# A change to a kernel

A Trainium2 kernel in raw Bass. Each change is traced through the code before it is run; then its result is given, and at the end why.

## The inputs

From the reference program:

~~~python
kernel_name = 'mk_gnn_resnorm_d4_gnn_r32_79ebe5'
~~~

The reference program's inputs, by name, type and shape:

~~~text
x: float32 [256, 768]
src: int32 [4352]
dst: int32 [4352]
L0_gnn_W1: float32 [768, 6144]
L0_gnn_a_src1: float32 [8, 768]
L0_gnn_a_dst1: float32 [8, 768]
L0_gnn_b1: float32 [6144]
L0_gnn_W2: float32 [6144, 768]
L0_gnn_a_src2: float32 [1, 768]
L0_gnn_a_dst2: float32 [1, 768]
L0_gnn_b2: float32 [768]
L1_gnn_W: float32 [768, 768]
L1_gnn_b: float32 [768]
L2_gnn_W1: float32 [768, 2048]
L2_gnn_att_src1: float32 [4, 512]
L2_gnn_att_dst1: float32 [4, 512]
L2_gnn_b1: float32 [2048]
L2_gnn_W2: float32 [2048, 768]
L2_gnn_att_src2: float32 [1, 768]
L2_gnn_att_dst2: float32 [1, 768]
L2_gnn_b2: float32 [768]
L3_gnn_W: float32 [64, 64]
L3_gnn_attn_l: float32 [1, 12, 64]
L3_gnn_attn_r: float32 [1, 12, 64]
L3_gnn_W_res: float32 [64, 64]
~~~

## The kernel

This version passes the check below. Parts that the changes do not touch are left out, as marked.

~~~python
from contextlib import ExitStack
import concourse.bass as bass
from concourse import mybir
F32 = mybir.dt.float32
F32R = mybir.dt.float32r
BF16 = mybir.dt.bfloat16
I32 = mybir.dt.int32
ALU = mybir.AluOpType
ACT = mybir.ActivationFunctionType
P = 128
BANK = 512
NEG_SLOPE = 0.2
# ... lines 13 to 15 left out
class GatLayer:
    def __init__(self, heads, width, att, head, pair, w1, w2, w2_used, w1_k, w2_k):
        self.heads, self.width = heads, width
        self.att, self.head, self.pair = att, head, pair
        self.w1, self.w2, self.w2_used = w1, w2, w2_used
        self.w1_k, self.w2_k = w1_k, w2_k
        self.blocks = width // P
        self.pairs = self.blocks // 2
def gnn_kernel(nc, x, src, dst,
# ... lines 25 to 28 left out
    N, D = x.shape
    T = N // P
    KD = D // P
    XP = KD // 2
    EC = src.shape[0] // P
    H0, C0 = l0_as1.shape
    H2, C2 = l2_as1.shape
    H3, C3 = l3_al.shape[1], l3_al.shape[2]
    assert T == 2 and KD % 2 == 0 and C0 == D and H3 * C3 == D and 2 * C3 == P and EC % 2 == 0
    KU = KD // 2
    UNIT = KU * D
    RING = T * D // N
    LEAD = EC % RING + RING
    L0 = GatLayer(H0, C0, att=0, head=0, pair=0, w1=0, w2=0, w2_used=0, w1_k=KU, w2_k=KU)
    L2 = GatLayer(H2, C2, att=H0 + 1, head=H0, pair=H0 * L0.pairs, w1=H0, w2=H0 + 1,
                  w2_used=2 * H0, w1_k=KU, w2_k=C2 // P // 2)
    HEAD_PIECES = {D: [(0, BANK), (BANK, D - BANK)], C2: [(0, C2)]}
    ACC_PIECES = [[(0, BANK), (BANK, D - BANK)], [(0, D - BANK), (D - BANK, BANK)]]
    with ExitStack() as ctx:
        def sb(name, shape, dt=F32):
            return ctx.enter_context(nc.sbuf_tensor(name, shape, dt))
        def sem(name):
            return ctx.enter_context(nc.semaphore(name))
        w_raw = sb("w_raw", [P, 4, UNIT])
        w_hi = sb("w_hi", [P, 4, UNIT], F32R)
        w_lo = sb("w_lo", [P, 4, UNIT], F32R)
        x_nat = sb("x_nat", [P, T, D])
        xb = sb("xb", [P, T, D])
        xt_hi = sb("xt_hi", [P, KD, N], F32R)
        xt_lo = sb("xt_lo", [P, KD, N], F32R)
        h_raw = sb("h_raw", [P, T, D])
        h_hi = sb("h_hi", [P, T, D], F32R)
        h_lo = sb("h_lo", [P, T, D], F32R)
        z = sb("z", [P, KD, N])
        z_pos = sb("z_pos", [P, 2, N])
        z_hi = sb("z_hi", [P, KD, N], F32R)
        z_lo = sb("z_lo", [P, KD, N], F32R)
        att_vec = sb("att_vec", [P, 2, D])
        product = sb("product", [P, 2, D], BF16)
        count = sb("count", [P, T, N])
        absent = sb("absent", [P, T, N])
        count_loop = sb("count_loop", [P, T, N])
        absent_loop = sb("absent_loop", [P, T, N])
        conv_t = sb("conv_t", [P, T, N])
# ... lines 73 to 75 left out
        logit = sb("logit", [P, T, N])
# ... lines 77 to 79 left out
        expd = sb("expd", [P, T, N])
        attn = sb("attn", [P, T, N])
        denom = sb("denom", [P, T])
        rdenom = sb("rdenom", [P, T])
        at_hi = sb("at_hi", [P, T, N], F32R)
        at_lo = sb("at_lo", [P, T, N], F32R)
# ... lines 86 to 97 left out
        zeros = sb("zeros", [P, P], F32R)
        iota_i = sb("iota_i", [P, N], I32)
        iota_b = sb("iota_b", [P, N], BF16)
        edge_i = sb("edge_i", [P, 2, EC], I32)
        edge_f = sb("edge_f", [P, 2, EC])
        degree = sb("degree", [P, T])
        dinv = sb("dinv", [P, T])
        w3 = sb("w3", [P, P])
        w3res = sb("w3res", [P, P])
        attn3_t = sb("attn3_t", [P, 2 * H3])
        w3_att = sb("w3_att", [P, KD, 4])
        onehot = h_raw[:, :, :].rearrange("p t d -> p (t d)").bitcast(BF16)[:, 0:RING * 2 * N]\
            .rearrange("p (c e n) -> p c e n", c=RING, e=2)
# ... lines 111 to 123 stand in the diff
        count_t = cut(T * N).rearrange("p (t n) -> p t n", t=T)
        exp3 = cut(2 * 2 * T * N).rearrange("p (b e t n) -> p b e t n", b=2, e=2, t=T)
        weight3 = cut(2 * T * N).rearrange("p (b t n) -> p b t n", b=2, t=T)
        discard3 = z[:, :, :].rearrange("p k n -> p (k n)").bitcast(BF16).rearrange("p (j n) -> p j n", n=N)
        sel3 = w_hi[0:2 * H3, 0, 0:H3 * P].rearrange("p (h n) -> p h n", h=H3)
        src_rows = w_hi[0:2 * H3, 1, 0:N]
        dst_rows = w_hi[0:2 * H3, 1, N:3 * N]
        src_parts = w_hi[:, 1, 3 * N:3 * N + T * 2 * H3].rearrange("p (t a h) -> p t a h", t=T, a=2)
        dst_parts = w_hi[:, 2, 0:T * 4 * H3].rearrange("p (t r a h) -> p t r a h", t=T, r=2, a=2)
        sel_col = sb("sel_col", [P, H3])
        score3 = sb("score3", [P, T, 2, H3])
        fifth3 = sb("fifth3", [P, T, 2, H3])
        top3 = sb("top3", [P, T, H3])
        neg_top3 = sb("neg_top3", [P, T, H3])
        neg_max3 = sb("neg_max3", [P, T, H3])
        shift3 = sb("shift3", [P, T, 2, H3])
        denom3 = sb("denom3", [P, T, H3])
        rdenom3 = sb("rdenom3", [P, T, H3])
        heads_ps = ctx.enter_context(nc.psum_tensor("heads_ps", [P, 4 * BANK], F32))
# ... lines 143 to 148 stand in the diff
        bias_landed = sem("bias_landed")
        vec_landed = sem("vec_landed")
        raw_landed = [sem(f"raw_landed{j}") for j in range(4)]
        split_hi = [sem(f"split_hi{j}") for j in range(4)]
        split_lo = [sem(f"split_lo{j}") for j in range(4)]
# ... lines 154 to 158 left out
        onehot_ready = sem("onehot_ready")
        onehot_used = sem("onehot_used")
        count_ready = sem("count_ready")
        degree_ready = sem("degree_ready")
        dinv_ready = sem("dinv_ready")
        conv_scaled = sem("conv_scaled")
        conv_turned = sem("conv_turned")
        conv_ready = sem("conv_ready")
        padded_turned = sem("padded_turned")
        padded_copied = sem("padded_copied")
        w3_scored = sem("w3_scored")
        w3_ready = sem("w3_ready")
# ... lines 171 to 174 left out
        h_done = sem("h_done")
# ... lines 176 to 196 left out
        z_ready = sem("z_ready")
        z_hi_ready = sem("z_hi_ready")
        z_lo_ready = sem("z_lo_ready")
        out_done = sem("out_done")
# ... lines 201 to 239 left out
        def pair_ps(ps, p):
            return ps[:, p * BANK:(p + 1) * BANK].rearrange("p (c n) -> p c n", c=2)
        def src_bank(p):
            return pair_ps(misc_ps, 0) if p == 0 else pair_ps(acc_ps, p % 3)
        def wide_ps(t, g):
            o = (2 * t + g) * BANK
            return heads_ps[:, o:o + KD // 2 * KC].rearrange("p (k n) -> p k n", k=KD // 2)
        def features_ps(t, g):
            return wide_ps(t, g)[:, :, 0:P].rearrange("p k (c n) -> p k c n", c=2)
        def sums_ps(t, g):
            o = (2 * t + g) * BANK
            return heads_ps[:, o:o + HG * (C3 + 1)].rearrange("p (h n) -> p h n", h=HG)
# ... lines 252 to 254 left out
        def _(sp):
            def load_first(L, w1, i):
                w = w1.rearrange("(k p) n -> p k n", p=P)
                for j in range(2):
                    if not (L is L0 and isinstance(i, int) and i == 0):
                        sp.wait_ge(split_lo[j], i + L.w1)
                    sp.dma_start(
                        w_raw[:, j, 0:L.w1_k * L.width].rearrange("p (k n) -> p k n", k=L.w1_k),
                        w[:, j * L.w1_k:(j + 1) * L.w1_k, bass.ds(i * L.width, L.width)],
                    ).then_inc(raw_landed[j], 16)
            def load_second(L, w2, i):
                w = w2.rearrange("(k p) n -> p k n", p=P)
                for j in range(2):
                    if not (L is L0 and isinstance(i, int) and i == 0):
                        sp.wait_ge(split_lo[2 + j], i + L.w2)
                    sp.dma_start(
                        w_raw[:, 2 + j, 0:L.w2_k * D].rearrange("p (k n) -> p k n", k=L.w2_k),
                        w[:, bass.ds(i * L.blocks + j * L.w2_k, L.w2_k), :],
                    ).then_inc(raw_landed[2 + j], 16)
            def load_vectors(L, a_src, a_dst, i):
                width = a_src.shape[1]
                if not (L is L0 and isinstance(i, int) and i == 0):
                    sp.wait_ge(scores_ready, i * 2 * T + 2 * T * L.att)
                for e, a in enumerate((a_src, a_dst)):
                    row = a[bass.ds(i, 1), :] if a.shape[0] > 1 else a[0:1, :]
                    sp.dma_start(att_vec[:, e, 0:width], row.broadcast_to([P, width]))\
                        .then_inc(vec_landed, 16)
            def load_vectors2(L, a_src, a_dst):
                sp.wait_ge(scores_ready, 2 * T * (L.att + L.heads))
                for e, a in enumerate((a_src, a_dst)):
                    sp.dma_start(att_vec[:, e, :], a[0:1, :].broadcast_to([P, D])).then_inc(vec_landed, 16)
# ... lines 286 to 296 left out
            sp.dma_start(padded[0:nb0, 0, :], l0_b1.rearrange("(a p) -> a p", p=P)).then_inc(padded_landed, 16)
            sp.dma_start(padded[0:nb2, 1, :], l2_b1.rearrange("(a p) -> a p", p=P)).then_inc(padded_landed, 16)
            for c in range(2):
                sp.dma_start(padded[0:C3, 2, c * C3:(c + 1) * C3], l3_w).then_inc(padded_landed, 16)
                sp.dma_start(padded[0:C3, 3, c * C3:(c + 1) * C3], l3_wres).then_inc(padded_landed, 16)
            sp.dma_start(padded[0:H3, 4, 0:C3], l3_al[0, :, :]).then_inc(padded_landed, 16)
            sp.dma_start(padded[H3:2 * H3, 4, 0:C3], l3_ar[0, :, :]).then_inc(padded_landed, 16)
# ... lines 304 to 307 left out
            with sp.Fori(1, L0.heads - 1) as i:
# ... lines 309 to 311 left out
            load_vectors(L0, l0_as1, l0_ad1, H0 - 1)
            load_first(L2, l2_w1, 0)
            load_second(L0, l0_w2, H0 - 1)
            load_vectors2(L0, l0_as2, l0_ad2)
            w = l1_w.rearrange("(k p) n -> p k n", p=P)
            for j in range(2):
                sp.wait_ge(split_lo[2 + j], H0)
                sp.dma_start(w_raw[:, 2 + j, :].rearrange("p (k n) -> p k n", k=KU),
                             w[:, j * KU:(j + 1) * KU, :]).then_inc(raw_landed[2 + j], 16)
# ... lines 321 to 325 left out
            with sp.Fori(1, L2.heads - 1) as i:
# ... lines 327 to 337 left out
        def _(act):
            act.dma_start(edge_i[:, 1, :], src.rearrange("(p c) -> p c", p=P)).then_inc(edges_landed, 16)
            def split_slot(j, use, size):
                act.wait_ge(raw_landed[j], 16 * use + 16)
                act.activation(w_hi[:, j, 0:size], w_raw[:, j, 0:size], ACT.Copy).then_inc(split_hi[j], 1)
            def first_slots(L, i):
                for j in range(2):
                    if not (L is L0 and isinstance(i, int) and i == 0):
                        act.wait_ge(h_done, T * (L.head + i))
                    split_slot(j, i + L.w1, L.w1_k * L.width)
            def second_slot(L, i, j):
                if L is L2 and isinstance(i, int) and i == 0:
                    act.wait_ge(out_done, T * 2)
                elif not (isinstance(i, int) and i == 0):
                    act.wait_ge(w2_used, i * 2 + (L.w2_used - 2 + j + 1))
                split_slot(2 + j, i + L.w2, L.w2_k * D)
            def xt_high(e):
                for p in range(XP):
                    act.wait_ge(xt_turned, XP * e + p + 1)
                    act.activation(xt_hi[:, 2 * p:2 * p + 2, :], pair_ps(acc_ps, p), ACT.Copy)\
# ... lines 358 to 363 left out
            def head(L, i, next_first):
                a = i + L.att
                first = L is L0 and isinstance(i, int) and i == 0
                last = isinstance(i, int) and i == L.heads - 1
                for t in range(T):
# ... lines 369 to 379 stand in the diff
                second_slot(L, i, 0)
                act.wait_ge(attn_turned, a + 1)
                act.activation(at_hi[:, :, :].rearrange("p s n -> p (s n)"), misc_ps[:, :], ACT.Copy)\
                    .then_inc(at_hi_ready, 1)
# ... lines 384 to 386 left out
                def elu_half(p):
                    g = i * L.pairs + (L.pair + p)
                    act.wait_ge(agg_done, g + 1)
                    if not first:
                        act.wait_ge(z_lo_ready, i * L.pairs + (L.pair + p + 1 - L.pairs))
                    for c in range(2):
                        k = 2 * p + c
                        act.activation(z[:, k, :], pair_ps(heads_ps, AGG_BANK[p])[:, c, :], ACT.Exp,
                                       bias=bias_now[:, 0, k:k + 1]).then_inc(elu_exp, 1)
                def z_high(p):
                    act.wait_ge(z_ready, i * L.pairs + (L.pair + p + 1))
                    act.activation(z_hi[:, 2 * p:2 * p + 2, :], z[:, 2 * p:2 * p + 2, :], ACT.Copy)\
                        .then_inc(z_hi_ready, 1)
                for p in range(L.pairs):
# ... lines 401 to 403 left out
                z_high(L.pairs - 1)
                if not last:
                    second_slot(L, i, 1)
            def second_attention(L, next_slots):
                a = L.att + L.heads
                act.wait_ge(h_lo_ready, L.head + L.heads)
                for t in range(T):
                    act.wait_ge(w2_used, t + (L.w2_used + 2 * L.heads - 1))
                    act.activation(h_raw[:, t, :], acc_ps[:, t * D:(t + 1) * D], ACT.Copy)\
                        .then_inc(h_copied, 1)
                for j in next_slots:
                    split_slot(j, H0, UNIT)
                exps(a)
                act.wait_ge(attn_turned, a + 1)
                act.activation(at_f32.rearrange("p s n -> p (s n)"), misc_ps[:, :], ACT.Copy)\
# ... lines 419 to 429 stand in the diff
            head(L0, L0.heads - 1, (L2, 0))
            second_attention(L0, [2, 3])
            xt_high(1)
            xt_high(2)
            head(L2, 0, (L2, 1))
            with act.Fori(1, L2.heads - 1) as i:
# ... lines 436 to 439 left out
            act.activation(count_t[:, :, :].rearrange("p t n -> p (t n)"), misc_ps[:, :], ACT.Copy)\
                .then_inc(count_t_ready, 1)
            for p in range(XP):
                act.wait_ge(xt_turned, XP * 3 + p + 1)
                act.activation(xt3[:, 2 * p:2 * p + 2, :], pair_ps(acc_ps, p), ACT.Copy).then_inc(xt3_ready, 1)
            act.wait_ge(src_turned, 1)
            act.activation(src_rows, misc_ps[0:2 * H3, 0:N], ACT.Copy).then_inc(src_rows_ready, 1)
            act.wait_ge(res3_done, 1)
            for t in range(T):
                act.activation(xb[:, t, :], acc_ps[:, t * D:(t + 1) * D], ACT.Copy).then_inc(res3_ready, 1)
            for t in range(T):
                for g in range(2):
                    act.activation(ft3[:, t, g * HG:(g + 1) * HG, 0:C3], features_ps(t, g), ACT.Copy)\
                        .then_inc(ft3_ready, 1)
            act.wait_ge(dst_turned, 1)
            act.activation(dst_rows, misc_ps[0:2 * H3, :], ACT.Copy).then_inc(dst_rows_ready, 1)
            for h in range(H3):
# ... lines 457 to 459 left out
                for s in range(T):
                    for e, by_src in enumerate((score3, fifth3)):
                        ins = act.activation(exp3[:, h % 2, e, s, :], pair_ps(acc_ps, h % 3)[:, e, :], ACT.Exp,
# ... lines 463 to 465 left out
        def _(pool):
            pool.memset(z[:, :, :], 0.0).then_inc(padded_zeroed, 1)
            pool.iota(iota_i[:, :], pattern=[[1, N]], base=0, channel_multiplier=0).then_inc(iota_ready, 1)
            pool.memset(ident[:, :], 0.0).then_inc(consts_zeroed, 1)
            pool.memset(ones[:, :], 1.0)
            pool.memset(zeros[:, :].bitcast(F32), 0.0)
            pool.memset(w3[:, :], 0.0)
            pool.memset(w3res[:, :], 0.0)
            pool.memset(w3_att[:, :, :], 0.0)
# ... lines 475 to 478 left out
            def low_slot(j, use, size):
                pool.wait_ge(split_hi[j], use + 1)
                pool.tensor_tensor(w_lo[:, j, 0:size], w_raw[:, j, 0:size], w_hi[:, j, 0:size].bitcast(F32),
                                   ALU.subtract).then_inc(split_lo[j], 1)
            def head(L, i, next_first):
                last = isinstance(i, int) and i == L.heads - 1
                if last:
                    low_slot(3, i + L.w2, L.w2_k * D)
                else:
                    Ln, n = next_first
                    low_slot(1, n + Ln.w1, Ln.w1_k * Ln.width)
                for p in range(L.pairs):
                    pool.wait_ge(z_hi_ready, i * L.pairs + (L.pair + p + 1))
                    ks = slice(2 * p, 2 * p + 2)
                    pool.tensor_tensor(z_lo[:, ks, :], z[:, ks, :], z_hi[:, ks, :].bitcast(F32),
                                       ALU.subtract).then_inc(z_lo_ready, 1)
                if not last:
                    low_slot(3, i + L.w2, L.w2_k * D)
                elif next_first is not None:
                    Ln, n = next_first
                    low_slot(1, n + Ln.w1, Ln.w1_k * Ln.width)
# ... lines 500 to 514 left out
            low_slot(0, 0, UNIT)
            pool.wait_ge(degree_ready, 1)
            pool.tensor_tensor(dinv[:, :], degree[:, :], minus_half[:, :], ALU.pow).then_inc(dinv_ready, 1)
# ... lines 518 to 520 left out
            with pool.Fori(1, L0.heads - 1) as i:
                head(L0, i, (L0, i + 1))
            head(L0, L0.heads - 1, (L2, 0))
            low_slot(3, H0, UNIT)
# ... lines 525 to 529 left out
            with pool.Fori(1, L2.heads - 1) as i:
# ... lines 531 to 533 left out
            pool.tensor_copy(w3_wide[:, :, 0:P], w3[:, :].rearrange("p (a n) -> p a n", a=1).broadcast_to([P, KD, P]))
            pool.tensor_copy(w3_wide[:, :, P:KC], w3_att[:, :, :]).then_inc(w3_widened, 1)
            pool.memset(ft3[:, :, :, C3:C3 + 1], 1.0)
            pool.tensor_tensor(sel_col[0:2 * H3, :], ident[0:2 * H3, 0:H3], ident[0:2 * H3, H3:2 * H3], ALU.add)\
                .then_inc(sel_col_ready, 1)
            pool.wait_ge(sel_col_ready, 1)
            pool.tensor_copy(sel3, sel_col[0:2 * H3, :].rearrange("p (h a) -> p h a", a=1)
                             .broadcast_to([2 * H3, H3, P])).then_inc(sel_ready, 1)
# ... lines 542 to 544 left out
        def _(dve):
            def low_slot(j, use, size):
                dve.wait_ge(split_hi[j], use + 1)
                dve.tensor_tensor(w_lo[:, j, 0:size], w_raw[:, j, 0:size], w_hi[:, j, 0:size].bitcast(F32),
                                  ALU.subtract).then_inc(split_lo[j], 1)
            def xt_low(e):
                for p in range(XP):
                    dve.wait_ge(xt_hi_ready, XP * e + p + 1)
                    ks = slice(2 * p, 2 * p + 2)
                    dve.tensor_tensor(xt_lo[:, ks, :], pair_ps(acc_ps, p), xt_hi[:, ks, :].bitcast(F32),
                                      ALU.subtract).then_inc(xt_lo_ready, 1)
            def attention(a, width, masks, low_h):
                counts, missing = masks
                dve.wait_ge(vec_landed, a * 32 + 32)
                for t in range(T):
                    dve.wait_ge(h_copied, a * T + t + 1)
                    for e, score in enumerate((score_src, score_dst)):
                        if t:
                            dve.wait_ge(scores_ready, a * 2 * T + e + 1)
                        dve.tensor_tensor_reduce(product[:, e, 0:width], h_raw[:, t, 0:width],
                                                 att_vec[:, e, 0:width], 1.0, 0.0, ALU.mult, ALU.add,
# ... lines 566 to 570 left out
                if low_h is not None:
# ... lines 572 to 574 left out
                for d in range(T):
                    ins = dve.tensor_tensor_reduce(logit[:, d, :], misc_ps[:, 0:N], missing[:, d, :], 1.0, -3e38,
# ... lines 577 to 587 left out
                    .then_inc(logit_ready, 1)
                for d in range(T):
                    dve.wait_ge(exp_ready, a * T + d + 1)
                    ins = dve.tensor_tensor_reduce(attn[:, d, :], expd[:, d, :], counts[:, d, :], 1.0, ATT_EPS,
                                                   ALU.mult, ALU.add, denom[:, d:d + 1])
# ... lines 593 to 598 stand in the diff
                nb = 0 if L is L0 else L0.heads * L0.blocks
                dve.tensor_copy(bias_now[:, :, 0:L.blocks], bias_col[:, :, bass.ds(i * L.blocks + nb, L.blocks)])\
                    .then_inc(bias_now_ready, 1)
                def low_h():
                    for t in range(T):
                        dve.wait_ge(h_hi_ready, (i + L.head) * T + t + 1)
                        if t == T - 1:
                            dve.wait_ge(scores_spread, a + 1)
# ... lines 607 to 612 stand in the diff
                    ins = dve.tensor_scalar(attn[:, d, :], attn[:, d, :], rdenom[:, d:d + 1], None, ALU.mult)
                ins.then_inc(attn_ready, 1)
                dve.wait_ge(at_hi_ready, i + (L.head + 1))
                dve.tensor_tensor(at_lo[:, :, :].rearrange("p s n -> p (s n)"), misc_ps[:, :],
                                  at_hi[:, :, :].rearrange("p s n -> p (s n)").bitcast(F32), ALU.subtract)\
                    .then_inc(at_lo_ready, 1)
                last = isinstance(i, int) and i == L.heads - 1
                if last:
                    low_slot(2, i + L.w2, L.w2_k * D)
                else:
                    Ln, n = next_first
                    low_slot(0, n + Ln.w1, Ln.w1_k * Ln.width)
                for p in range(L.pairs):
                    dve.wait_ge(elu_exp, i * (2 * L.pairs) + 2 * (L.pair + p + 1))
                    if p:
                        dve.wait_ge(z_ready, i * L.pairs + (L.pair + p))
                    for c in range(2):
                        k = 2 * p + c
                        ins = dve.tensor_scalar(z_pos[:, c, :], pair_ps(heads_ps, AGG_BANK[p])[:, c, :],
                                                bias_now[:, 1, k:k + 1], bias_now[:, 2, k:k + 1], ALU.max, ALU.add)
                    ins.then_inc(elu_pos, 1)
                    dve.wait_ge(elu_pos, i * L.pairs + (L.pair + p + 1))
                    ks = slice(2 * p, 2 * p + 2)
                    dve.scalar_tensor_tensor(z[:, ks, :], z[:, ks, :], 1.0, z_pos[:, :, :], ALU.min, ALU.add)\
                        .then_inc(z_ready, 1)
                if not last:
                    low_slot(2, i + L.w2, L.w2_k * D)
                elif next_first is not None:
                    Ln, n = next_first
                    low_slot(0, n + Ln.w1, Ln.w1_k * Ln.width)
            def layer_norm(l, sum_tile):
                for t in range(T):
                    if l < 3:
                        dve.wait_ge(out_done, T * l + t + 1)
                    sum_tile(t).then_inc(y_ready, 1)
                    dve.wait_ge(y_ready, T * l + t + 1)
                    for c in range(2):
                        ins = dve.bn_stats(stats[:, t, c, :], y[:, t, c * (D // 2):(c + 1) * (D // 2)])
# ... lines 651 to 653 left out
                        .then_inc(var_ready, 1)
                for t in range(T):
                    dve.wait_ge(rstd_ready, T * l + t + 1)
                    dve.tensor_scalar(x_nat[:, t, :], y[:, t, :], mean_var[:, t, 0:1], rstd[:, t:t + 1],
# ... lines 658 to 663 stand in the diff
                    return dve.scalar_tensor_tensor(y[:, t, :], heads_ps[:, 2 * t * BANK:2 * t * BANK + D],
                                                    rdenom[:, t:t + 1], xb[:, t, :], ALU.mult, ALU.add)
                layer_norm(l, attended)
            dve.wait_ge(iota_ready, 1)
# ... lines 668 to 671 left out
            def onehots(c, b):
                for e in range(2):
                    ins = dve.tensor_scalar(onehot[:, b, e, :], iota_b[:, :], edge_f[:, e, bass.ds(c, 1)], None,
                                            ALU.is_equal)
                ins.then_inc(onehot_ready, 1)
            for c in range(LEAD):
# ... lines 678 to 689 stand in the diff
            dve.wait_ge(consts_ready, 1)
            dve.tensor_copy(count_loop[:, :, :], count[:, :, :]).then_inc(count_ready, 1)
            dve.wait_ge(count_ready, 2)
            for t in range(T):
# ... lines 694 to 699 left out
            dve.tensor_scalar(absent[:, :, :], count[:, :, :], 0.0, MASKED, ALU.is_equal, ALU.mult)
# ... lines 701 to 703 left out
            dve.tensor_copy(attn3_t[:, :], acc_ps[:, BANK:BANK + 2 * H3])
            dve.tensor_copy(bias_col[:, 0, 0:nb0], acc_ps[:, 0:nb0])
            dve.tensor_copy(bias_col[:, 0, nb0:NB], acc_ps[:, P:P + NB - nb0])
            for c in range(2):
                q = slice(c * C3, (c + 1) * C3)
                dve.tensor_copy(w3[q, q], acc_ps[q, 2 * P:2 * P + C3])
                ins = dve.tensor_copy(w3res[q, q], acc_ps[q, 3 * P:3 * P + C3])
            ins.then_inc(padded_copied, 1)
            dve.wait_ge(dinv_ready, 1)
            for t in range(T):
                ins = dve.tensor_scalar(attn[:, t, :], count_loop[:, t, :], dinv[:, t:t + 1], None, ALU.mult)
            ins.then_inc(conv_scaled, 1)
# ... lines 716 to 734 stand in the diff
            layer_norm(1, lambda t: dve.tensor_tensor(y[:, t, :], heads_ps[:, 2 * t * BANK:2 * t * BANK + D],
                                                      xb[:, t, :], ALU.add))
            xt_low(2)
            head(L2, 0, looped, (L2, 1))
            with dve.Fori(1, L2.heads - 1) as i:
# ... lines 740 to 742 left out
            for t in range(T):
                dve.wait_ge(ft3_done, t + 1)
                for g in range(2):
                    scored = wide_ps(t, g)[:, :, P:KC].rearrange("p k (e c) -> p e k c", e=2)
                    ins = dve.tensor_copy(score3[:, t, :, g * HG:(g + 1) * HG]
                                          .rearrange("p e (k c) -> p e k c", c=2), scored)
# ... lines 749 to 756 left out
            for p in range(H3 // 2):
# ... lines 758 to 760 left out
                ps = src_bank(p)
                for c in range(2):
                    for d in range(T):
                        ins = dve.tensor_tensor_reduce(discard3[:, (4 * p + 2 * c + d) % 12, :], ps[:, c, :],
# ... lines 765 to 767 left out
            dve.wait_ge(masked3, H3 // 2)
# ... lines 769 to 782 left out
            def normalise3(g):
                dve.wait_ge(agg3_done, HG * (g + 1))
                hs = slice(g * HG, (g + 1) * HG)
                for t in range(T):
                    ins = dve.tensor_scalar(denom3[:, t, hs], sums_ps(t, g)[:, :, C3], ATT_EPS, None, ALU.max)
# ... lines 788 to 791 left out
                for t in range(T):
                    for j in range(HG):
                        h = g * HG + j
                        ins = dve.scalar_tensor_tensor(y[:, t, h * C3:(h + 1) * C3], sums_ps(t, g)[:, j, 0:C3],
                                                       rdenom3[:, t, h:h + 1], xb[:, t, h * C3:(h + 1) * C3],
# ... lines 797 to 799 left out
            for h in range(H3):
# ... lines 801 to 817 left out
        def _(pe):
            def product_d(slots, width, use, per_slot):
                for t in range(T):
                    for k in range(KD):
                        j = slots + k // per_slot
                        o = (k % per_slot) * width
                        if t == 0 and k % per_slot == 0:
                            pe.wait_ge(split_lo[j], use + 1)
                        tile_k = slice(t * P, (t + 1) * P)
                        for x_part, w_parts in ((xt_hi, (w_hi, w_lo)), (xt_lo, (w_hi,))):
                            for w_part in w_parts:
                                for at, size in HEAD_PIECES[width]:
                                    ins = pe.matmul(heads_ps[:, 2 * t * BANK + at:2 * t * BANK + at + size],
# ... lines 831 to 837 stand in the diff
                    j = 2 + k // L.w2_k
                    o = (k % L.w2_k) * D
                    if k % 2 == 0:
                        pe.wait_ge(z_hi_ready, i * L.pairs + (L.pair + k // 2 + 1))
                    if k % L.w2_k == 0:
                        pe.wait_ge(split_lo[j], i + (L.w2 + 1))
                    for t in range(T):
                        for w_part in (w_hi, w_lo):
                            for at, size in ACC_PIECES[t]:
                                pe.matmul(acc_ps[:, t * D + at:t * D + at + size],
                                          z_hi[:, k, t * P:(t + 1) * P], w_part[:, j, o + at:o + at + size],
                                          start=False, stop=False, skip_group_check=True)
                for t in range(T):
                    for at, size in ACC_PIECES[t]:
                        for k in range(L.blocks):
                            j = 2 + k // L.w2_k
                            o = (k % L.w2_k) * D
                            if t == 0 and at == 0 and k % 2 == 0:
                                pe.wait_ge(z_lo_ready, i * L.pairs + (L.pair + k // 2 + 1))
                            ins = pe.matmul(acc_ps[:, t * D + at:t * D + at + size],
                                            z_lo[:, k, t * P:(t + 1) * P], w_hi[:, j, o + at:o + at + size],
                                            start=False, stop=False, skip_group_check=True)
                        if (t, at) in ((1, 0), (1, D - BANK)):
                            ins.then_inc(w2_used, 1)
            def product_z(L, i, ks):
                for k in ks:
                    j = 2 + k // L.w2_k
                    o = (k % L.w2_k) * D
                    if k % 2 == 0:
                        pe.wait_ge(z_lo_ready, i * L.pairs + (L.pair + k // 2 + 1))
                    if k % L.w2_k == 0:
                        pe.wait_ge(split_lo[j], i + (L.w2 + 1))
                    for t in range(T):
                        for z_part, w_parts in ((z_hi, (w_hi, w_lo)), (z_lo, (w_hi,))):
                            for w_part in w_parts:
                                for at, size in ACC_PIECES[t]:
                                    ins = pe.matmul(acc_ps[:, t * D + at:t * D + at + size],
                                                    z_part[:, k, t * P:(t + 1) * P],
                                                    w_part[:, j, o + at:o + at + size],
                                                    start=False, stop=False, skip_group_check=True)
                    if k % L.w2_k == L.w2_k - 1:
                        ins.then_inc(w2_used, 1)
            def spread_scores(a):
                pe.wait_ge(diag_ready, a + 1)
                pe.matmul(misc_ps[:, 0:N], ones[:, :], score_diag[:, :, :].rearrange("p t n -> p (t n)"),
                          start=True, stop=True).then_inc(scores_spread, 1)
            def turn_attention(a, ready, value):
                pe.wait_ge(ready, value)
                for s in range(T):
                    for d in range(T):
# ... lines 888 to 929 stand in the diff
                    product_z(L, i - 1, range(L.blocks - 1, L.blocks))
                pe.wait_ge(h_lo_ready, i + (L.head + 1))
                pe.wait_ge(at_lo_ready, i + (L.head + 1))
                for p in range(L.pairs):
                    for c in range(2):
                        block_k = slice((2 * p + c) * P, (2 * p + c + 1) * P)
                        for s in range(T):
                            for h_part, a_part in ((h_hi, at_hi), (h_hi, at_lo), (h_lo, at_hi)):
                                ins = pe.matmul(pair_ps(heads_ps, AGG_BANK[p])[:, c, :], h_part[:, s, block_k],
                                                a_part[:, s, :], start=(s == 0 and a_part is at_hi and h_part is h_hi),
                                                stop=(s == T - 1 and h_part is h_lo))
                    ins.then_inc(agg_done, 1)
            def clear_sums():
                for b in range(3):
                    pe.matmul(acc_ps[:, b * BANK:(b + 1) * BANK], zeros[:, :],
                              xt_hi[:, 0:2, :].rearrange("p k n -> p (k n)"), start=True, stop=False,
# ... lines 946 to 952 stand in the diff
                    for s in range(T):
                        for at, size in HEAD_PIECES[D]:
                            ins = pe.matmul(heads_ps[:, 2 * t * BANK + at:2 * t * BANK + at + size],
                                            at_f32[:, s, t * P:(t + 1) * P], h_raw[:, s, at:at + size],
                                            start=(s == 0), stop=(s == T - 1))
                    ins.then_inc(out_done, 1)
            def turn_x():
                for p in range(XP):
                    for c in range(2):
                        k = 2 * p + c
                        for t in range(T):
# ... lines 964 to 982 stand in the diff
            pe.wait_ge(xt_lo_ready, XP)
            head(L0, 0)
            with pe.Fori(1, L0.heads) as i:
# ... lines 986 to 991 stand in the diff
                    k = 2 * p + c
                    for s in range(T):
                        ins = pe.matmul(pair_ps(acc_ps, p)[:, c, :], x_nat[:, s, k * P:(k + 1) * P],
# ... lines 995 to 1006 stand in the diff
            product_z_last(L2)
            second_attention(L2, 2)
            for s in range(T):
                for d in range(T):
# ... lines 1011 to 1016 stand in the diff
            pe.wait_ge(w3_widened, 1)
            for t in range(T):
                for k in range(KD):
                    ins = pe.matmul(wide_ps(t, k // (KD // 2))[:, k % (KD // 2), :],
                                    xt3[:, k, t * P:(t + 1) * P], w3_wide[:, k, :], start=True, stop=True)
                ins.then_inc(ft3_done, 1)
            for t in range(T):
                for k in range(KD):
                    o = t * D + k * P
                    ins = pe.matmul(acc_ps[:, o:o + P], xt3[:, k, t * P:(t + 1) * P], w3res[:, :],
# ... lines 1027 to 1030 left out
            for t in range(T):
                ins = pe.transpose(misc_ps[0:2 * H3, t * P:(t + 1) * P],
# ... lines 1033 to 1036 left out
            for p in range(H3 // 2):
                if p == 1:
                    pe.wait_ge(res3_ready, T)
                if p >= 4:
                    pe.wait_ge(masked3, p - 2)
# ... lines 1042 to 1047 stand in the diff
                    o = r * N + t * P
                    ins = pe.transpose(misc_ps[0:2 * H3, o:o + P],
                                       dst_parts[:, t, r, :, :].bitcast(F32).rearrange("p a h -> p (a h)"), ident[:, :])
            ins.then_inc(dst_turned, 1)
            pe.wait_ge(dst_rows_ready, 1)
            pe.wait_ge(ft3_ready, T * 2)
            def spread3(h):
                if h >= 3:
                    pe.wait_ge(exp3_ready, h - 2)
                pe.matmul(acc_ps[:, h % 3 * BANK:(h % 3 + 1) * BANK], sel3[:, h, :], dst_rows,
# ... lines 1058 to 1065 left out
            for h in range(H3 + 2):
                if h < H3:
# ... lines 1068 to 1090 left out
~~~

## The check

Each version is built for the chip and then run in the instruction-level simulator with its race detector on. The run must end, and the outputs must be finite and agree with the reference within bounds. A version can fail by a data race, a semaphore race, a deadlock, NaN or inf, wrong values, a read of memory that it has not written, or a refusal by the build. The simulator fills memory that was never written with NaN and refuses most reads of bytes that still belong to an earlier tile.

## Change 1, to the kernel above

~~~diff
--- before.py
+++ after.py
@@ -111,13 +111,11 @@
         padded = z[:, :, :].rearrange("p k n -> p (k n)")[:, 0:5 * P].rearrange("p (a n) -> p a n", a=5)
         HG = H3 // 2
         KC = P + 4
-        room = iter(range(4 * UNIT))
         whole = w_raw[:, :, :].rearrange("p a n -> p (a n)")
+        taken = [0]
         def cut(size):
-            at = next(room)
-            for _ in range(size - 1):
-                next(room)
-            return whole[:, at:at + size]
+            taken[0] += size
+            return whole[:, taken[0] - size:taken[0]]
         xt3 = cut(KD * N).rearrange("p (k n) -> p k n", k=KD)
         w3_wide = cut(KD * KC).rearrange("p (k n) -> p k n", k=KD)
         ft3 = cut(T * H3 * (C3 + 1)).rearrange("p (t h c) -> p t h c", t=T, h=H3)
@@ -143,6 +141,7 @@
         acc_ps = ctx.enter_context(nc.psum_tensor("acc_ps", [P, 3 * BANK], F32))
         misc_ps = ctx.enter_context(nc.psum_tensor("misc_ps", [P, BANK], F32))
         AGG_BANK = [0, 2, 3]
+        WARM_SCORES, WARM_SOFTMAX, WARM_NORM, WARM_SHIFTS = 24, 14, 14, 12
         x_landed = sem("x_landed")
         edges_landed = sem("edges_landed")
         padded_landed = sem("padded_landed")
@@ -369,11 +368,19 @@
                     act.wait_ge(h_done, (i + L.head) * T + t + 1)
                     if t == 0 and not first:
                         act.wait_ge(h_lo_ready, i + L.head)
+                    if t == 0 and first:
+                        act.wait_ge(onehot_used, EC)
                     act.activation(h_raw[:, t, 0:L.width], heads_ps[:, 2 * t * BANK:2 * t * BANK + L.width],
                                    ACT.Copy).then_inc(h_copied, 1)
                     act.wait_ge(h_copied, a * T + t + 1)
                     act.activation(h_hi[:, t, 0:L.width], h_raw[:, t, 0:L.width], ACT.Copy)\
                         .then_inc(h_hi_ready, 1)
+                if first:
+                    act.wait_ge(conv_turned, 1)
+                    act.wait_ge(dinv_ready, 1)
+                    for s in range(T):
+                        act.activation(conv_t[:, s, :], pair_ps(misc_ps, 0)[:, s, :], ACT.Copy,
+                                       scale=dinv[:, s:s + 1]).then_inc(conv_ready, 1)
                 if next_first is not None:
                     first_slots(*next_first)
                 exps(a)
@@ -419,11 +426,6 @@
                     .then_inc(at_f32_ready, 1)
             xt_high(0)
             first_slots(L0, 0)
-            act.wait_ge(conv_turned, 1)
-            act.wait_ge(dinv_ready, 1)
-            for s in range(T):
-                act.activation(conv_t[:, s, :], pair_ps(misc_ps, 0)[:, s, :], ACT.Copy,
-                               scale=dinv[:, s:s + 1]).then_inc(conv_ready, 1)
             head(L0, 0, (L0, 1))
             with act.Fori(1, L0.heads - 1) as i:
                 head(L0, i, (L0, i + 1))
@@ -593,6 +595,13 @@
                 ins.then_inc(exp_counted, 1)
                 dve.wait_ge(exp_counted, a + 1)
                 dve.reciprocal(rdenom[:, :], denom[:, :]).then_inc(rdenom_ready, 1)
+            def collect_w3():
+                dve.wait_ge(w3_scored, 1)
+                for c in range(2):
+                    q = slice(c * C3, (c + 1) * C3)
+                    scored = acc_ps[q, BANK + 2 * P:BANK + 2 * P + 2 * H3].rearrange("p (e k c) -> p k e c", e=2, c=2)
+                    ins = dve.tensor_copy(w3_att[q, :, c:c + 3:2], scored[:, :, :, c])
+                ins.then_inc(w3_ready, 1)
             def head(L, i, masks, next_first):
                 a = i + L.att
                 first = L is L0 and isinstance(i, int) and i == 0
@@ -607,6 +616,8 @@
                         ins = dve.tensor_tensor(h_lo[:, t, 0:L.width], h_raw[:, t, 0:L.width],
                                                 h_hi[:, t, 0:L.width].bitcast(F32), ALU.subtract)
                     ins.then_inc(h_lo_ready, 1)
+                    if first:
+                        collect_w3()
                 attention(a, L.width, masks, low_h)
                 dve.wait_ge(rdenom_ready, a + 1)
                 for d in range(T):
@@ -658,6 +669,8 @@
                                       ALU.subtract, ALU.mult).then_inc(x_ready, 1)
             def second_attention(L, l, masks):
                 attention(L.att + L.heads, D, masks, None)
+                if L is L0:
+                    low_slot(2, H0, UNIT)
                 dve.wait_ge(rdenom_ready, L.att + L.heads + 1)
                 dve.wait_ge(xb_ready, T * (l + 1))
                 def attended(t):
@@ -678,12 +691,15 @@
                 if c >= RING:
                     dve.wait_ge(onehot_used, c - RING + 1)
                 onehots(c, c % RING)
-            with dve.Fori(0, (EC - LEAD) // RING) as g:
+            with dve.Fori(0, (EC - LEAD) // RING - 1) as g:
                 for b in range(RING):
                     dve.wait_ge(onehot_used, g * RING + (LEAD + b - RING + 1))
                     onehots(g * RING + (LEAD + b), (LEAD + b) % RING)
             xt_low(0)
             low_slot(1, 0, UNIT)
+            for c in range(EC - RING, EC):
+                dve.wait_ge(onehot_used, c - RING + 1)
+                onehots(c, c % RING)
             dve.wait_ge(onehot_used, EC)
             dve.tensor_copy(count[:, :, :].rearrange("p t n -> p (t n)"), misc_ps[:, :]).then_inc(count_ready, 1)
             dve.wait_ge(count_ready, 1)
@@ -716,19 +732,12 @@
             dve.wait_ge(padded_copied, 1)
             dve.tensor_scalar(bias_col[:, 1, :], bias_col[:, 0, :], -1.0, None, ALU.mult)
             dve.tensor_scalar(bias_col[:, 2, :], bias_col[:, 0, :], -1.0, None, ALU.add).then_inc(padded_copied, 1)
-            dve.wait_ge(w3_scored, 1)
-            for c in range(2):
-                q = slice(c * C3, (c + 1) * C3)
-                scored = acc_ps[q, BANK + 2 * P:BANK + 2 * P + 2 * H3].rearrange("p (e k c) -> p k e c", e=2, c=2)
-                ins = dve.tensor_copy(w3_att[q, :, c:c + 3:2], scored[:, :, :, c])
-            ins.then_inc(w3_ready, 1)
             dve.wait_ge(padded_copied, 2)
             plain, looped = (count, absent), (count_loop, absent_loop)
             head(L0, 0, plain, (L0, 1))
             with dve.Fori(1, L0.heads - 1) as i:
                 head(L0, i, plain, (L0, i + 1))
             head(L0, L0.heads - 1, plain, (L2, 0))
-            low_slot(2, H0, UNIT)
             second_attention(L0, 0, plain)
             xt_low(1)
             dve.wait_ge(xb_ready, T * 2)
@@ -831,7 +840,8 @@
                                                     x_part[:, k, tile_k], w_part[:, j, o + at:o + at + size],
                                                     start=(k == 0 and x_part is xt_hi and w_part is w_hi),
                                                     stop=(k == KD - 1 and x_part is xt_lo))
-                    yield ins
+                        if k % per_slot == per_slot - 1:
+                            yield t, k == KD - 1, ins
             def product_z_last(L):
                 i = L.heads - 1
                 for k in range(L.blocks):
@@ -888,42 +898,60 @@
                         o = s * N + d * P
                         ins = pe.transpose(misc_ps[:, o:o + P], attn[:, d, s * P:(s + 1) * P], ident[:, :])
                 ins.then_inc(attn_turned, 1)
-            def turn_conv():
+            def turn_padded():
                 pe.wait_ge(padded_landed, 16 * 8)
                 for n in range(5):
                     ins = pe.transpose(acc_ps[:, n * P:(n + 1) * P], padded[:, n, :], ident[:, :])
                 ins.then_inc(padded_turned, 1)
+            def turn_conv():
+                pe.wait_ge(padded_copied, 1)
+                pe.matmul(acc_ps[:, BANK + 2 * P:BANK + 2 * P + 2 * H3], padded[:, 2, :], attn3_t[:, :],
+                          start=True, stop=True).then_inc(w3_scored, 1)
                 pe.wait_ge(conv_scaled, 1)
                 for s in range(T):
                     for d in range(T):
                         o = s * N + d * P
                         ins = pe.transpose(misc_ps[:, o:o + P], attn[:, d, s * P:(s + 1) * P], ident[:, :])
                 ins.then_inc(conv_turned, 1)
-            def score_w3():
-                pe.wait_ge(padded_copied, 1)
-                pe.matmul(acc_ps[:, BANK + 2 * P:BANK + 2 * P + 2 * H3], padded[:, 2, :], attn3_t[:, :],
-                          start=True, stop=True).then_inc(w3_scored, 1)
-                pe.wait_ge(w3_ready, 1)
-                pe.wait_ge(conv_ready, T)
+            def count_chunk(b, start, stop):
+                for t in range(T):
+                    ins = pe.matmul(misc_ps[:, t * N:(t + 1) * N], onehot[:, b, 0, t * P:(t + 1) * P],
+                                    onehot[:, b, 1, :], start=start and t == 0, stop=stop and t == T - 1,
+                                    skip_group_check=True)
+                ins.then_inc(onehot_used, 1)
+            def keep_warm(ps, count):
+                for _ in range(count):
+                    pe.matmul(ps, zeros[:, :], xt_hi[:, 0:2, :].rearrange("p k n -> p (k n)"),
+                              start=True, stop=True)
             def head(L, i):
                 a = i + L.att
                 first = L is L0 and isinstance(i, int) and i == 0
                 fresh = isinstance(i, int) and i == 0
                 if not fresh:
                     pe.wait_ge(z_ready, i * L.pairs + (L.pair + 1 - L.pairs))
-                for t, ins in enumerate(product_d(0, L.width, i + L.w1, L.w1_k)):
-                    ins.then_inc(h_done, 1)
-                    if t == 0 and not fresh:
-                        pe.wait_ge(z_ready, i * L.pairs + L.pair)
-                    if t == 0 and first:
-                        turn_conv()
+                for t, tile_done, ins in product_d(0, L.width, i + L.w1, L.w1_k):
+                    if tile_done:
+                        ins.then_inc(h_done, 1)
+                        if t == 0 and not fresh:
+                            pe.wait_ge(z_ready, i * L.pairs + L.pair)
+                        if t == 0 and first:
+                            for c in range(EC - RING, EC):
+                                pe.wait_ge(onehot_ready, c + 1)
+                                count_chunk(c % RING, False, False)
+                    elif t == 0 and first:
+                        turn_padded()
                 if first:
-                    score_w3()
-                    clear_sums()
+                    turn_conv()
                 if not fresh:
                     product_z(L, i - 1, range(0, 2))
+                if first:
+                    pe.wait_ge(conv_ready, T)
                 spread_scores(a)
-                if not fresh:
+                if fresh:
+                    if first:
+                        pe.wait_ge(w3_ready, 1)
+                    clear_sums()
+                else:
                     product_z(L, i - 1, range(2, L.blocks - 1))
                 turn_attention(a, attn_ready, i + (L.head + 1))
                 if not fresh:
@@ -946,7 +974,9 @@
                               skip_group_check=True)
             def second_attention(L, l):
                 a = L.att + L.heads
+                keep_warm(heads_ps[:, 0:BANK], WARM_SCORES)
                 spread_scores(a)
+                keep_warm(heads_ps[:, 0:BANK], WARM_SOFTMAX)
                 turn_attention(a, exp_counted, a + 1)
                 pe.wait_ge(at_f32_ready, l // 2 + 1)
                 for t in range(T):
@@ -964,19 +994,13 @@
                             ins = pe.transpose(pair_ps(acc_ps, p)[:, c, t * P:(t + 1) * P],
                                                x_nat[:, t, k * P:(k + 1) * P], ident[:, :])
                     ins.then_inc(xt_turned, 1)
-            def count_chunk(b, start, stop):
-                for t in range(T):
-                    ins = pe.matmul(misc_ps[:, t * N:(t + 1) * N], onehot[:, b, 0, t * P:(t + 1) * P],
-                                    onehot[:, b, 1, :], start=start and t == 0, stop=stop and t == T - 1,
-                                    skip_group_check=True)
-                ins.then_inc(onehot_used, 1)
             for c in range(LEAD):
                 pe.wait_ge(onehot_ready, c + 1)
                 count_chunk(c % RING, c == 0, False)
             pe.wait_ge(x_landed, 16)
             pe.wait_ge(consts_ready, 1)
             turn_x()
-            with pe.Fori(0, (EC - LEAD) // RING) as g:
+            with pe.Fori(0, (EC - LEAD) // RING - 1) as g:
                 for b in range(RING):
                     pe.wait_ge(onehot_ready, g * RING + (LEAD + b + 1))
                     count_chunk((LEAD + b) % RING, False, False)
@@ -986,6 +1010,7 @@
                 head(L0, i)
             product_z_last(L0)
             second_attention(L0, 0)
+            keep_warm(misc_ps[:, :], WARM_NORM)
             pe.wait_ge(x_ready, T)
             for p in range(XP):
                 for c in range(2):
@@ -995,12 +1020,13 @@
                                         conv_t[:, s, :], start=(s == 0), stop=(s == T - 1))
                 ins.then_inc(xt_turned, 1)
             pe.wait_ge(xt_lo_ready, XP * 2)
-            for ins in product_d(2, D, H0, KU):
-                ins.then_inc(out_done, 1)
+            for t, tile_done, ins in product_d(2, D, H0, KU):
+                if tile_done:
+                    ins.then_inc(out_done, 1)
+            keep_warm(misc_ps[:, :], WARM_NORM)
             pe.wait_ge(x_ready, T * 2)
             turn_x()
             pe.wait_ge(xt_lo_ready, XP * 3)
-            clear_sums()
             head(L2, 0)
             with pe.Fori(1, L2.heads) as i:
                 head(L2, i)
@@ -1011,6 +1037,7 @@
                     o = s * N + d * P
                     ins = pe.transpose(misc_ps[:, o:o + P], count[:, d, s * P:(s + 1) * P], ident[:, :])
             ins.then_inc(count_turned, 1)
+            keep_warm(acc_ps[:, 0:BANK], WARM_NORM)
             pe.wait_ge(x_ready, T * 3)
             turn_x()
             pe.wait_ge(xt3_ready, XP)
@@ -1042,6 +1069,7 @@
                 for c in range(2):
                     ins = pe.matmul(src_bank(p)[:, c, :], sel3[:, 2 * p + c, :], src_rows, start=True, stop=True)
                 ins.then_inc(src_spread, 1)
+            keep_warm(misc_ps[:, :], WARM_SHIFTS)
             pe.wait_ge(dst_split, 2)
             for r in range(2):
                 for t in range(T):
~~~

### Trace

1. Hunks in order.
- `cut`: counter in place of an iterator, over `w_raw`.
- Four `WARM_*` constants.
- ACT `head`: a wait on `onehot_used` before `h_raw`; the `conv_t` scaling (misc_ps) moves in from before `head(L0, 0)`.
- DVE: `collect_w3` (acc_ps bank 1, `w3_att`) moves into `low_h` of the first head; `low_slot(2, H0, UNIT)` moves after `attention` in `second_attention`.
- DVE and PE: the last RING one-hot chunks leave the Fori.
- PE `product_d` yields per weight slot; `turn_padded` is split out and `score_w3` folded into `turn_conv`; `clear_sums` moves into fresh heads.
- PE `keep_warm` on heads bank 0, misc_ps and acc bank 0.

2. Sizes. KD is even, acc_ps is 3*512 columns and holds T*D, and `D - BANK` must be positive, so D=768, KD=6, XP=3, KU=3, N=256, RING=6, C3=64, H3=12. The first `cut(size)` returns `[0:size]`, the next starts at that size: the old offsets exactly. Closed.

3. Chunk counts. LEAD = EC%6+6, so EC-LEAD is a multiple of 6. The Fori takes one group fewer and `range(EC - RING, EC)` the remaining 6, on DVE and PE alike. With EC=32 as an example: LEAD=8, Fori trips g=0,1,2 cover 8..25, the tail 26..31. Slots are `c % RING` on both sides, since `(LEAD+b)%RING` equals c%6. EC is `src.shape[0] // P` = 4352 // 128 = 34 here, so LEAD=10, the Fori makes 3 trips over 10..27 and the tail is 28..33.

4. Can the DVE tail stall? For c=EC-1 it waits `onehot_used` at EC-6, which PE reaches by the end of its Fori, before `pe.wait_ge(xt_lo_ready, XP)`. DVE runs `xt_low(0)` and `low_slot(1, 0, UNIT)` first. These need `xt_high(0)` and `first_slots(L0, 0)` on ACT, which need only `turn_x` and DMA. No cycle.

5. PE `head(L0, 0)`. Yields come at k=2 and k=5 for each t. At t=0,k=2, `tile_done` is False, so `turn_padded` writes acc_ps[0:640]. Are readers of acc_ps finished? PE passed `xt_lo_ready` 3; `xt_low` waits `xt_hi_ready`, so the ACT reads are finished too. `padded_landed` 16*8 matches 2+4+2 DMAs. At k=3 PE waits `split_lo[1]`, given by DVE before its tail. At k=5 `h_done` becomes 1, then six chunks add into misc_ps. Between LEAD and here nothing else writes misc_ps, so accumulation continues on set bits. At t=1,k=2 neither branch fires; at k=5 `h_done` becomes 2.

6. `onehot` aliases `h_raw`: 6*2*256 bf16 is 6144 bytes, the whole [T, D] row. ACT now writes `h_raw` earlier than the conv wait. Could it overwrite live one-hots? `if t == 0 and first: act.wait_ge(onehot_used, EC)` covers the PE reads, and DVE wrote before those. PE issues the chunks right after `h_done` 1 with no wait on ACT copying h. No race, no cycle.

7. conv chain. DVE copies count after `onehot_used` EC, then degree, dinv from Pool, then `conv_scaled`. PE `turn_conv` waits `padded_copied` 1, writes acc columns 768..791 (bank 1) with `w3_scored`, then waits `conv_scaled` and transposes into misc_ps. DVE's count copy precedes `conv_scaled`, and the padded reads precede `padded_copied`; the Trainium skill's VectorE page calls the drain a start gap and no visibility fence, but PE's wait is on the last copy's completion in a strict FIFO. ACT then scales misc_ps into `conv_t` after `conv_turned`. PE's `pe.wait_ge(conv_ready, T)` stands before `spread_scores(a)`, the next misc_ps writer. Closed.

8. Does moving `collect_w3` behind scores make a cycle? DVE `low_h` waits `scores_spread` 1 at t=1. PE reaches `spread_scores(0)` needing `conv_ready` 2 and `diag_ready` 1. `conv_ready` needs ACT after two h copies and DVE's `conv_scaled`, before DVE's head. `diag_ready` comes from DVE scoring, which needs `h_copied`. None needs `w3_ready`. After the spread, PE waits `w3_ready`, and DVE sends it with `w3_scored` long satisfied. `clear_sums` then overwrites acc_ps only after that read. Closed. The reader of `w3_att` is Pool's much later `w3_wide` copy; its preceding waits are partly left out, but the write still falls within the first head.

9. The `padded` bytes are z: `padded[:, 2, :]` is read in `turn_conv`; z is next written by `elu_half` after `agg_done`, later on PE. `attn` read by the conv transposes is rewritten by DVE after `exp_ready`, which follows `logit_ready` and `scores_spread`, later on PE than the transposes. Both ordered.

10. `clear_sums` in L2's first head. PE has passed `xt_lo_ready` 9, so acc_ps is free; the first accumulation there is `product_z` of head 1, later. The L0 case is step 8. Bits are set and zeros written before any `start=False` there.

11. `low_slot(2, H0, UNIT)` after `attention`. ACT does `split_slot(2)` and `(3)` before `exps`, waiting only for `raw_landed` and `w2_used`. SP's l1 load waits `split_lo[2+j]` at H0, earlier uses. PE needs `split_lo[2]` at H0+1 only in `product_d(2, ...)`, after `second_attention`. DVE reaches the split before waiting `out_done`. No cycle.

12. `keep_warm` operands: `zeros` and `xt_hi[:, 0:2, :]` are F32R, 128x128 and 512 columns, one bank. Both are written before, and xt_hi's next writers wait for later `xt_turned`, so the reads are ordered; the Trainium skill's TensorE page has matmuls finish in program order.

13. Heads bank 0 in `second_attention`: is it still read by elu? `product_z_last` waits every `z_lo_ready`; z_lo follows z_hi, which follows `z_ready`, which follows the DVE read, which follows `elu_exp`. Free. The second burst comes before out matmuls that restart with `s == 0`. Clean.

14. misc_ps after `second_attention`: its last reader is ACT's `at_f32` copy, and PE passed `at_f32_ready`. The next writer is L2's spread. The burst after L1's `product_d` meets no reader either. Acc bank 0 after `count_turned`: the ACT h copies precede DVE scoring and `diag_ready`, which PE waited for. Then `turn_x` rewrites it. Closed.

15. misc_ps before `dst_split` looks worst, since `src_bank(0)` is misc_ps and DVE reads it. PE at p=4 waits `masked3` 2, and at p=5 `masked3` 3. The final `dve.wait_ge(masked3, H3 // 2)` shows one increment per p, so p=0 is finished. The dst transposes then rewrite all 512 columns of the rows ACT reads. No collision.

16. `low_h` of later heads, `out_done` (two per layer, L1's through `tile_done`) and `h_done` counts are unchanged. Fori heads have `first` False, so no extra increments arise.

17. Weighing: no fault was found. The riskiest new access is the `WARM_SHIFTS` burst into misc_ps, closed by `pe.wait_ge(masked3, p - 2)`; next is ACT's early `h_raw` write, closed by the `onehot_used` wait. Residual doubt is in unprinted waits. The forecast is a pass.

Verdict before the run: it passes the check (chance of passing: 90 in 100).

### Result

The version passed the check.

## Why change 1 passed

A near version produced NaN or inf:

~~~text
NonfiniteError: h_raw has 32 nan elements, 0.1953125%
~~~

From that version to this one:

~~~diff
--- before.py
+++ after.py
@@ -369,4 +369,6 @@
                     if t == 0 and not first:
                         act.wait_ge(h_lo_ready, i + L.head)
+                    if t == 0 and first:
+                        act.wait_ge(onehot_used, EC)
                     act.activation(h_raw[:, t, 0:L.width], heads_ps[:, 2 * t * BANK:2 * t * BANK + L.width],
                                    ACT.Copy).then_inc(h_copied, 1)
~~~

The weak place is `h_raw`, whose bytes also hold the six one-hot slots: `onehot = h_raw[...].bitcast(BF16)`. This change makes PE issue the last RING count chunks after the first tile's `ins.then_inc(h_done, 1)`. `h_done` therefore no longer means that counting is over, and ACT's copy of tile t=0 (768 fp32, 3072 bytes, slots 0 to 2 at 1024 bytes each) may land on live one-hots. The added `act.wait_ge(onehot_used, EC)` stops it: each `onehot_used` increment sits on a chunk's last matmul, and the Trainium skill's TensorE page has matmuls complete in program order.

The near version lacks only that wait and its `if`. Its message names `h_raw`: 32 NaN at 0.1953125% gives 16384 elements, 128 x 128, which is the size of `onehot[:, b, 0, t * P:(t + 1) * P]`. Likely the count matmul read fp32 bits of h as bf16; the message does not name the instruction. In the starting kernel all count chunks preceded `product_d` on PE, and ACT also waited for `conv_turned` before its first head.

The deciding rule comes from the code: a write to a buffer under two names has to be ordered, here by a wait, after the other name's last reader of those bytes.

On a chip. No chip run of this version is shown, and a pass in the simulator leaves that open.

The trace in hindsight. Step 6 decided it: it sized the alias at 6144 bytes, saw the chunks follow `h_done` 1, and closed on the `onehot_used` wait, which the near version's failure confirms as necessary. Step 17 ranked this second, behind a place the near run does not concern.

Step 11 is false in "waiting only for `raw_landed` and `w2_used`": ACT's `second_attention` first has `act.wait_ge(h_lo_ready, L.head + L.heads)`, value H0 for L0. That increment comes from the last head's `low_h`, earlier on DVE, so no cycle follows.

Step 15 infers the `masked3` increments from a final wait; the increments are left out. Step 8 leaves Pool's waits open. The pass settles these for this check only.

To carry over. When work that reads an aliased buffer is moved behind the semaphore increment that releases the other name's writer, check that this writer now waits for the moved work's own last read.
